# A change to a kernel

A Trainium2 kernel in raw Bass. Each change is traced through the code before it is run; then its result is given, and at the end why.

## The inputs

From the reference program:

~~~python
kernel_name = 'mk_decoder_preln_d1_seqx_r8_7b2801'
~~~

The reference program's inputs, by name, type and shape:

~~~text
x: float32 [128, 64, 128]
ctx_1024: float32 [128, 64, 128]
L0_attn_Wq: float32 [128, 128]
L0_attn_Wk: float32 [8, 128]
L0_attn_Wv: float32 [8, 128]
L0_xattn_Wi0: float32 [512, 256]
L0_xattn_Wh0: float32 [512, 128]
L0_xattn_bi0: float32 [512]
L0_xattn_bh0: float32 [512]
L0_xattn_Wi1: float32 [512, 128]
L0_xattn_Wh1: float32 [512, 128]
L0_xattn_bi1: float32 [512]
L0_xattn_bh1: float32 [512]
L0_xattn_Wq: float32 [128, 128]
L0_xattn_Wo: float32 [128, 256]
L0_xattn_bo: float32 [128]
L0_ffn_router_W: float32 [128, 8]
L0_ffn_router_b: float32 [8]
L0_ffn_W1: float32 [8, 128, 512]
L0_ffn_b1: float32 [8, 512]
L0_ffn_W2: float32 [8, 512, 128]
L0_ffn_b2: float32 [8, 128]
~~~

## The kernel

This version passes the check below. Parts that the changes do not touch are left out, as marked.

~~~python
from contextlib import ExitStack
import concourse.bass as bass
from concourse import mybir
F32 = mybir.dt.float32
# ... lines 5 to 10 stand in the diff
P = 128
B, T, D = 128, 64, 128
NPAIR = B // 2
NH, DK = 16, 8
HG = 4
EPS = 1e-5
GB = B // 2
GP = GB // 2
NE, FF = 8, 512
# ... lines 20 to 38 stand in the diff
        ones = sbp("ones", [P, P])
        pm = sbp("pm", [P, 2])
        X = sbp("X", [P, NPAIR * D])
        Xp = X[:, :].rearrange("p (n d) -> p n d", d=D)
        XA = X[:, :].rearrange("p (t b) -> p t b", b=B)
        s_const = sem("s_const")
        recurrence_ctx = ExitStack()
        def sbr(name, shape, dt=F32):
            return recurrence_ctx.enter_context(nc.sbuf_tensor(name, shape, dt))
        KH = sbr("KH", [P, 2, B * T], F16)
        VH = sbr("VH", [P, 2, NPAIR, D], F16)
        XT = sbr("XT", [P, 2, T, B], F16)
        WL = sbr("WL", [P, 20, 2, P], F16)
# ... lines 52 to 54 left out
        II = sbr("II", [P, 64])
# ... lines 56 to 60 left out
        with ExitStack() as c1:
            def sb(name, shape, dt=F32):
                return c1.enter_context(nc.sbuf_tensor(name, shape, dt))
            def ps(name, shape, dt=F32):
                return c1.enter_context(nc.psum_tensor(name, shape, dt))
# ... lines 66 to 104 left out
            with nc.Block() as block:
                @block.sync
                def _(sync):
                    sync.dma_start(CT, ctxT).then_inc(s_ctx, 16)
                    sync.dma_start(xwq_sb[:, :], xwq).then_inc(s_wo, 16)
                    sync.dma_start(wo_sb[:, :, :], woT.rearrange("(a p) n -> p a n", a=2)).then_inc(s_wo, 16)
                    sync.dma_start(bo_sb[:, :], bo.rearrange("(p a) -> p a", a=1)).then_inc(s_wo, 16)
                    sync.dma_start(Xp, x.rearrange("(n two) t d -> (two t) n d", two=2)).then_inc(s_x, 16)
                    sync.wait_ge(s_x, 16)
# ... lines 114 to 178 left out
                def _(dve):
# ... lines 180 to 198 left out
                    def step(ins):
                        nonlocal n
                        n += 1
                        ins.then_inc(v_sc, 1)
                        dve.wait_ge(v_sc, n)
# ... lines 204 to 231 left out
                    def step2(ins):
                        nonlocal n2
                        n2 += 1
                        ins.then_inc(v_b, 1)
                        dve.wait_ge(v_b, n2)
# ... lines 237 to 248 left out
                    for blk in range(20):
                        col = (S0 if blk < 12 else S1) + (8 if blk % 4 == 2 else 0)
                        dve.wait_ge(a_w, blk + 1)
                        nc.vector.scalar_tensor_tensor(WL[:, blk, 1, :], wl32[:, blk * P:(blk + 1) * P],
                                                       sc[:, col:col + 1], WL[:, blk, 0, :],
                                                       ALU.mult, ALU.subtract).then_inc(v_w, 1)
                    dve.wait_ge(a_w, 21)
                    nc.vector.scalar_tensor_tensor(WO2[:, 1, :], wo_sb[:, 1, :], sc[:, SV:SV + 1], WO2[:, 0, :],
                                                   ALU.mult, ALU.subtract).then_inc(v_w, 1)
                    for c in range(16):
                        dve.wait_ge(a_k, c + 1)
                        nc.vector.scalar_tensor_tensor(KH[:, 1, c * 512:(c + 1) * 512], psA[:, c % 2, :],
                                                       sc[:, SK:SK + 1], KH[:, 0, c * 512:(c + 1) * 512],
                                                       ALU.mult, ALU.subtract).then_inc(v_k, 1)
                        dve.wait_ge(a_v, c + 1)
                        nc.vector.scalar_tensor_tensor(
# ... lines 265 to 270 stand in the diff
            def ps(name, shape, dt=F32):
                return c2.enter_context(nc.psum_tensor(name, shape, dt))
# ... lines 273 to 278 left out
            st6 = sb("st6", [P, NPAIR, 6])
            mv = sb("mv", [P, NPAIR, 2])
            sd = sb("sd", [P, NPAIR])
            rs = sb("rs", [P, NPAIR])
            xn = sb("xn", [P, 2, D])
# ... lines 284 to 295 left out
            psT = ps("psT", [P, 2, 512])
            psO = ps("psO", [P, 512])
            s_w2 = sem("s_w2")
            v_c = sem("v_c")
            v_st = sem("v_st")
            a_sd = sem("a_sd")
            v_rs = sem("v_rs")
            v_xn = sem("v_xn")
            p_xt = sem("p_xt")
            a_xt = sem("a_xt")
# ... lines 306 to 311 left out
            v_sub = sem("v_sub")
# ... lines 313 to 323 left out
            with nc.Block() as block:
                @block.sync
                def _(sync):
                    sync.dma_start(wq_sb[:, :], wqT).then_inc(s_w2, 16)
                    sync.dma_start(wk_sb[:, :], wkT).then_inc(s_w2, 16)
                    sync.dma_start(wv_sb[:, :], wvT).then_inc(s_w2, 16)
# ... lines 330 to 385 left out
                    def two(i):
                        front(i + 1, 1)
                        scores(i + 1, 1)
                        back(i, 0)
                        front(i + 2, 0)
                        scores(i + 2, 0)
                        back(i + 1, 1)
# ... lines 393 to 421 left out
                    def two(i):
                        front(i + 1, 1)
                        back(i, 0)
                        front(i + 2, 0)
                        back(i + 1, 1)
# ... lines 427 to 433 left out
                def _(dve):
# ... lines 435 to 501 left out
                    def two(i):
                        front(i + 1, 1, at(i + 1))
                        mid(i + 1, 1)
                        back(i, 0, at(i))
                        front(i + 2, 0, at(i + 2))
                        mid(i + 2, 0)
                        back(i + 1, 1, at(i + 1))
                    two(0)
                    with dve.Fori(2, NPAIR - 2, 2) as i:
                        two(i)
                    front(NPAIR - 1, 1, at(NPAIR - 1))
# ... lines 513 to 518 stand in the diff
            st6 = sb("st6b", [P, NPAIR, 6])
            mv = sb("mvb", [P, NPAIR, 2])
            sd = sb("sdb", [P, NPAIR])
            rs = sb("rsb", [P, NPAIR])
            xn = sb("xnb", [P, 8, D])
            psX = c3.enter_context(nc.psum_tensor("psX", [P, 2, 512], F32))
            s_x1 = sem("s_x1")
            v_st = sem("v_st3")
            a_sd = sem("a_sd3")
            v_rs = sem("v_rs3")
            v_xn = sem("v_xn3")
            p_xt = sem("p_xt3")
            a_xt = sem("a_xt3")
# ... lines 532 to 534 left out
            with nc.Block() as block:
                @block.sync
                def _(sync):
                    sync.dma_start(x1_dram.rearrange("(n two) t d -> (two t) n d", two=2), Xp).then_inc(s_x1, 16)
                    sync.wait_ge(s_x1, 16)
                @block.tensor
                def _(pe):
                    for c in range(NC4):
                        if c >= 2:
                            pe.wait_ge(v_xt, c - 1)
                        for n in range(4):
                            pe.wait_ge(v_xn, 4 * c + n + 1)
                            mm = nc.tensor.transpose(psX[:, c % 2, n * P:(n + 1) * P], xn[:, (4 * c + n) % 8, :], ident[:, :])
                        mm.then_inc(p_xt, 1)
# ... lines 549 to 551 left out
                def _(act):
                    act.wait_ge(v_st3z, 1)
                    nc.scalar.activation(sd[:, :], sd[:, :], ACT.Sqrt).then_inc(a_sd, 1)
                    for c in range(NC4):
                        act.wait_ge(p_xt, c + 1)
                        nc.scalar.activation(parts(0, c), psX[:, c % 2, :].rearrange("p (b t) -> p b t", t=T),
                                             ACT.Copy, scale=S).then_inc(a_xt, 1)
                @block.vector
                def _(dve):
# ... lines 561 to 569 left out
                    dve.wait_ge(v_rs, 1)
                    for c in range(NC4 + 1):
                        if c < NC4:
                            if c >= 2:
                                dve.wait_ge(p_xt, c - 1)
                            for n in range(4 * c, 4 * c + 4):
                                nc.vector.tensor_scalar(xn[:, n % 8, :], Xp[:, n, :], mv[:, n, 0:1], rs[:, n:n + 1],
                                                        ALU.subtract, ALU.mult).then_inc(v_xn, 1)
                        if c >= 1:
                            k = c - 1
                            dve.wait_ge(a_xt, k + 1)
# ... lines 581 to 586 stand in the diff
            class Group:
                pass
            G = []
            for g in range(2):
# ... lines 591 to 594 left out
                q.gt = [sb(f"gt{l}_{t}", [P, 4, GB]) for l in range(2)]
                q.u = [sb(f"u{l}_{t}", [P, 2, GB]) for l in range(2)]
                q.c = [sb(f"c{l}_{t}", [P, GB]) for l in range(2)]
# ... lines 598 to 634 left out
                q.s_z = [sem(f"z{l}_{t}") for l in range(2)]
                q.s_tg = [sem(f"tg{l}_{t}") for l in range(2)]
                q.s_tc = [sem(f"tc{l}_{t}") for l in range(2)]
                q.s_uv = [sem(f"uv{l}_{t}") for l in range(2)]
                q.s_c = [sem(f"c{l}_{t}") for l in range(2)]
                q.s_os = [sem(f"os{l}_{t}") for l in range(2)]
                q.s_h = [sem(f"h{l}_{t}") for l in range(2)]
# ... lines 642 to 647 stand in the diff
                half(G[0], G[1], 1, 0)
                with eng.Fori(1, T - 1) as t:
                    half(G[1], G[0], t, t)
                    half(G[0], G[1], t + 1, t)
# ... lines 652 to 657 stand in the diff
                    def product(out, blk, mov, first=False):
                        for k, (w, m) in enumerate(((0, 0), (1, 0), (0, 1))):
                            mm = nc.tensor.matmul(out, WL[:, blk, w, :], mov[m], start=False, stop=False,
                                                  skip_group_check=True)
                        return mm
                    def gates(q, layer, blk, mov):
                        for j in range(4):
                            mm = product(q.z[layer][:, j * GB:(j + 1) * GB], blk + j, mov)
                        return mm
                    def bias(q, layer):
# ... lines 668 to 733 left out
                def _(act):
                    def half(L, A, lt, at):
# ... lines 736 to 758 left out
                        if A:
                            act.wait_ge(A.s_ar, at + 1)
                            wait(act, A.s_ao, at)
                            nc.scalar.activation(A.a32[:, :], A.ar[:, :], ACT.Tanh, bias=bo_sb[:, 0:1],
                                                 scale=sc[:, IV:IV + 1]).then_inc(A.s_ta, 1)
# ... lines 764 to 769 stand in the diff
                        for tile in (q.c[0], q.c[1]):
                            pool.memset(tile[:, :], 0.0).then_inc(s_zero, 1)
# ... lines 772 to 799 left out
                def _(dve):
                    dve.wait_ge(s_zero, 18)
                    def half(L, A, lt, at):
# ... lines 803 to 811 left out
                        def hidden(l):
                            dve.wait_ge(L.s_tc[l], lt + 1)
                            dve.wait_ge(L.s_os[l], lt + 1)
                            nc.vector.tensor_tensor(L.h[l][:, 0:GB, 0], L.os[l][:, :], L.tc[l][:, :],
                                                    ALU.mult).then_inc(L.s_h[l], 1)
                            nc.vector.tensor_tensor(L.h32[l][:, :], L.os[l][:, :], L.tc[l][:, :],
                                                    ALU.mult).then_inc(L.s_h32[l], 1)
                            dve.wait_ge(L.s_h32[l], lt + 1)
                            dve.wait_ge(L.s_h[l], 2 * lt + 1)
                            nc.vector.tensor_tensor(L.h[l][:, 0:GB, 1], L.h32[l][:, :], L.h[l][:, 0:GB, 0],
                                                    ALU.subtract).then_inc(L.s_h[l], 1)
# ... lines 823 to 849 left out
                        if L:
                            hidden(1)
                        if A:
                            dve.wait_ge(A.s_mx, at + 1)
                            nc.vector.tensor_reduce(A.ar[:, :].rearrange("p (n b) -> p n b", b=2), A.Mv,
                                                    AX.X, ALU.add).then_inc(A.s_ar, 1)
                        if A:
                            dve.wait_ge(A.s_ta, at + 1)
                            nc.vector.tensor_scalar(A.a[:, :, 0], A.a32[:, :], S, None, ALU.mult).then_inc(A.s_ah, 1)
                            dve.wait_ge(A.s_ah, 2 * at + 1)
                            nc.vector.scalar_tensor_tensor(A.a[:, :, 1], A.a32[:, :], S, A.a[:, :, 0],
# ... lines 861 to 1074 stand in the diff
    from concourse.bass_utils import run_bass_kernel_spmd
    g = {k: np.asarray(v) for k, v in inputs.items()}
    c = np.ascontiguousarray
    ctx = g["ctx_1024"]
    arrays = {
        "x": g["x"], "ctxT": c(ctx.transpose(2, 0, 1).reshape(D, B * T)),
        "wqT": c(g["L0_attn_Wq"].T), "wkT": c(g["L0_attn_Wk"].T), "wvT": c(g["L0_attn_Wv"].T),
        "wi0T": c(g["L0_xattn_Wi0"].T), "wh0T": c(g["L0_xattn_Wh0"].T),
        "bi0": g["L0_xattn_bi0"], "bh0": g["L0_xattn_bh0"],
        "wi1T": c(g["L0_xattn_Wi1"].T), "wh1T": c(g["L0_xattn_Wh1"].T),
# ... lines 1085 to 1091 stand in the diff
    aps = {}
    feed = {}
    for name, a in arrays.items():
        a = c(a)
# ... lines 1096 to 1101 stand in the diff
~~~

## The check

Each version is built for the chip and then run in the instruction-level simulator with its race detector on. The run must end, and the outputs must be finite and agree with the reference within bounds. A version can fail by a data race, a semaphore race, a deadlock, NaN or inf, wrong values, a read of memory that it has not written, or a refusal by the build. The simulator fills memory that was never written with NaN and refuses most reads of bytes that still belong to an earlier tile.

## Change 1, to the kernel above

~~~diff
--- before.py
+++ after.py
@@ -5,6 +5,7 @@
 F16 = mybir.dt.float16
 BF16 = mybir.dt.bfloat16
 I32 = mybir.dt.int32
+U32 = mybir.dt.uint32
 ALU = mybir.AluOpType
 ACT = mybir.ActivationFunctionType
 AX = mybir.AxisListType
@@ -20,19 +21,27 @@
 FC = FF // P
 WIDE = 512 // GP
 PAD = (WIDE - 4) // 2
-NSPLIT = 20
+NSPLIT = 28
 S = 4096.0
-NTILE = T
+NT = B * T // P + NE
 WX0, WA0, WH0, WI1, WH1 = 0, 4, 8, 12, 16
 def wait(eng, semaphore, value):
     if not (isinstance(value, int) and value <= 0):
         eng.wait_ge(semaphore, value)
-def decoder_kernel(nc, x, ctxT, ctx, wqT, wkT, wvT, wi0T, wh0T, bi0, bh0, wi1T, wh1T, bi1, bh1,
-                   xwq, woT, bo, rw, rb, w1, b1T, w2, b2, out):
+def decoder_kernel(nc, x, ctxT, wqT, wkT, wvT, wi0T, wh0T, bi0, bh0, wi1T, wh1T, bi1, bh1,
+                   xwq, woT, bo, rw, rb, w1, b1, w2, b2, out):
     x1_dram = nc.dram_tensor("x1_scratch", [B, T, D], F32, kind="Internal").ap()
+    xs_dram = nc.dram_tensor("sorted_x", [NT * P, D], F32, kind="Internal").ap()
+    ys_dram = nc.dram_tensor("sorted_y", [NT * P, D], F32, kind="Internal").ap()
     with ExitStack() as persist:
+        block_sems = []
         def sem(name):
-            return persist.enter_context(nc.semaphore(name))
+            block_sems.append(nc.alloc_semaphore(name=name))
+            return block_sems[-1]
+        def clear_semaphores():
+            nc.clear_and_free_semaphores(block_sems)
+            nc.all_engine_barrier()
+            block_sems.clear()
         def sbp(name, shape, dt=F32):
             return persist.enter_context(nc.sbuf_tensor(name, shape, dt))
         ident = sbp("ident", [P, P])
@@ -265,6 +274,7 @@
                             VH[:, 1, 4 * c:4 * c + 4, :].rearrange("p n d -> p (n d)"), psV[:, c % 2, :],
                             sc[:, SV:SV + 1], VH[:, 0, 4 * c:4 * c + 4, :].rearrange("p n d -> p (n d)"),
                             ALU.mult, ALU.subtract).then_inc(v_v, 1)
+        clear_semaphores()
         with ExitStack() as c2:
             def sb(name, shape, dt=F32):
                 return c2.enter_context(nc.sbuf_tensor(name, shape, dt))
@@ -513,6 +523,7 @@
                     mid(NPAIR - 1, 1)
                     back(NPAIR - 2, 0, at(NPAIR - 2))
                     back(NPAIR - 1, 1, at(NPAIR - 1))
+        clear_semaphores()
         with ExitStack() as c3:
             def sb(name, shape, dt=F32):
                 return c3.enter_context(nc.sbuf_tensor(name, shape, dt))
@@ -581,6 +592,7 @@
                             nc.vector.scalar_tensor_tensor(
                                 parts(1, k), psX[:, k % 2, :].rearrange("p (b t) -> p b t", t=T), S, parts(0, k),
                                 ALU.mult, ALU.subtract).then_inc(v_xt, 1)
+        clear_semaphores()
         with ExitStack() as c4:
             def sb(name, shape, dt=F32):
                 return c4.enter_context(nc.sbuf_tensor(name, shape, dt))
@@ -642,6 +654,9 @@
                 q.s_h32 = [sem(f"h32{l}_{t}") for l in range(2)]
                 G.append(q)
             s_zero = sem("s_zero")
+            zt = sb("zt", [P, 8 * D])
+            v_zt = sem("v_zt")
+            d_z = sem("d_z")
             def run_halves(half, eng):
                 half(G[0], None, 0, None)
                 half(G[1], G[0], 0, 0)
@@ -652,6 +667,13 @@
                 half(G[1], G[0], T - 1, T - 1)
                 half(None, G[1], None, T - 1)
             with nc.Block() as block:
+                @block.sync
+                def _(sync):
+                    sync.wait_ge(v_zt, 1)
+                    for k in range(NT // 8):
+                        sync.dma_start(xs_dram[k * 8 * P:(k + 1) * 8 * P, :].rearrange("(p j) d -> p (j d)", j=8),
+                                       zt[:, :]).then_inc(d_z, 16)
+                    sync.wait_ge(d_z, 16 * (NT // 8))
                 @block.tensor
                 def _(pe):
                     pe.wait_ge(s_zero, 18)
@@ -764,6 +786,7 @@
                     run_halves(half, act)
                 @block.gpsimd
                 def _(pool):
+                    pool.memset(zt[:, :], 0.0).then_inc(v_zt, 1)
                     for q in G:
                         for tile in (q.h[0], q.h[1], q.a, q.pm):
                             pool.memset(tile[:, :, :], 0.0).then_inc(s_zero, 1)
@@ -861,214 +884,348 @@
                                                            ALU.mult, ALU.subtract).then_inc(A.s_ah, 1)
                     run_halves(half, dve)
         recurrence_ctx.close()
+        clear_semaphores()
         with ExitStack() as c5:
             def sb(name, shape, dt=F32):
                 return c5.enter_context(nc.sbuf_tensor(name, shape, dt))
             def ps(name, shape, dt=F32):
                 return c5.enter_context(nc.psum_tensor(name, shape, dt))
             X2 = sb("X2", [P, T, D])
-            w1_sb = sb("w1_sb", [P, NE, FF])
-            w2_sb = sb("w2_sb", [P, NE, FC, D])
-            b1_sb = sb("b1_sb", [P, NE, FC])
-            b2_sb = sb("b2_sb", [NE, D])
+            XN = X[:, :].rearrange("p (t d) -> p t d", d=D)
+            w1_sb = sb("w1_sb", [P, NE * FF])
+            w2_sb = sb("w2_sb", [P, NE * FC * D])
+            b1_sb = sb("b1_sb", [P, NE * FF])
+            b2_sb = sb("b2_sb", [P, NE * D])
             rw_sb = sb("rw_sb", [P, NE])
             rbb = sb("rbb", [P, NE])
             wgt = sb("wgt", [P, NE])
+            upper = sb("upper", [P, P])
             st6 = sb("st6c", [P, T, 6])
             mv = sb("mvc", [P, T, 2])
             sd = sb("sdc", [P, T])
             rs = sb("rsc", [P, T])
-            xn = sb("xnc", [P, 8, D])
+            xT = sb("xTc", [P, 2, 512])
             lg = sb("lg", [P, T, NE])
             m1 = sb("m1", [P, T])
             eg = sb("eg", [P, T, NE])
-            cd = sb("cd", [P, T, NE])
-            gate = sb("gate", [P, T, NE])
-            gc = sb("gc", [P, 4 * NE])
-            gT = sb("gT", [NE, 2, 512])
-            hid = sb("hid", [P, 4, 512])
-            acc = sb("acc", [P, 2, 4, D])
-            psT = ps("psT5", [P, 2, 512])
-            psH = ps("psH", [P, 3, 512])
+            one = sb("one", [P, T, NE])
+            gate = sb("gate", [P, T])
+            tot = sb("tot", [P, T, NE])
+            cum = sb("cum", [P, NE, T])
+            onesT = sb("onesT", [P, T])
+            cnt = sb("cnt", [P, NE])
+            cnti = sb("cnti", [P, NE], I32)
+            pad = sb("pad", [P, NE])
+            end = sb("end", [P, NE])
+            slotf = sb("slotf", [P, T])
+            slot = sb("slot", [P, T], U32)
+            tilestart = sb("tilestart", [P, NT])
+            past = sb("past", [P, NT, NE])
+            tex = sb("tex", [P, NT])
+            etab = sb("etab", [P, 2, NT], I32)
+            xg = sb("xg", [P, 2, D])
+            xgT = sb("xgT", [P, 2, P])
+            hb = sb("hb", [P, 2, FF])
+            hT = sb("hT", [P, 2, FC, P])
+            ys = sb("ys", [P, 2, D])
+            psX = ps("psX5", [P, 2, 512])
+            psH = ps("psH", [P, 2, 512])
+            psHT = ps("psHT", [P, 2, 512])
             psY = ps("psY", [P, 2, 512])
-            psG = ps("psG", [P, 512])
-            names = ("s_ld s_wf s_rb v5 p5a v5x v5st a5sd v5rs v5n p5t a5t p5l v5l v5g a5g p5g a5gt "
-                     "p5h v5h p5y v5y s_out v5cst g5c").split()
-            q = {n: sem(n) for n in names}
+            psL, psU, psN = psH[:, 0, :], psH[:, 1, :], psHT[:, 0, :]
+            s_x2 = sem("s_x2")
+            s_wf = sem("s_wf")
+            p_a = sem("p_a5")
+            v_x2 = sem("v_x2")
+            v_st = sem("v_st5")
+            a_sd = sem("a_sd5")
+            v_rs = sem("v_rs5")
+            v_xn = sem("v_xn5")
+            p_t = sem("p_t5")
+            a_t = sem("a_t5")
+            p_l = sem("p_l5")
+            v_r = sem("v_r5")
+            v_one = sem("v_one")
+            v_sub = sem("v_sub5")
+            a_eg = sem("a_eg")
+            p_n = sem("p_n5")
+            v_slot = sem("v_slot")
+            g_c = sem("g_c")
+            v_c = sem("v_c5")
+            d_sc = sem("d_sc")
+            d_xg = [sem(f"d_xg{u}") for u in range(2)]
+            p_xt = sem("p_xt5")
+            a_xt = sem("a_xt5")
+            p_h = sem("p_h")
+            v_hb = sem("v_hb")
+            p_ht = sem("p_ht")
+            a_ht = sem("a_ht")
+            p_y = sem("p_y")
+            v_ys = sem("v_ys")
+            d_ys = [sem(f"d_ys{u}") for u in range(2)]
+            d_yg = [sem(f"d_yg{c}") for c in range(T // 4)]
+            v_out = sem("v_out")
+            d_out = sem("d_out")
             NCH = T // 4
+            x_rows = xs_dram.rearrange("(j p) d -> p j d", p=P)
+            y_rows = ys_dram.rearrange("(j p) d -> p j d", p=P)
             with nc.Block() as block:
                 @block.sync
                 def _(sync):
-                    sync.dma_start(X2[:, :, :], x1_dram).then_inc(q["s_ld"], 16)
-                    sync.dma_start(w1_sb[:, :, :], w1.rearrange("e p f -> p e f")).then_inc(q["s_wf"], 16)
-                    sync.dma_start(w2_sb[:, :, :, :], w2.rearrange("e (c p) n -> p e c n", p=P)).then_inc(q["s_wf"], 16)
-                    sync.dma_start(b1_sb[:, :, :], b1T).then_inc(q["s_wf"], 16)
-                    sync.dma_start(b2_sb[:, :], b2).then_inc(q["s_wf"], 16)
-                    sync.dma_start(rw_sb[:, :], rw).then_inc(q["s_wf"], 16)
-                    sync.dma_start(rbb[:, :], rb.rearrange("(a n) -> a n", a=1).broadcast_to([P, NE])).then_inc(q["s_wf"], 16)
-                    with sync.Fori(0, NCH) as c:
-                        sync.wait_ge(q["v5y"], (NE + 1) * c + NE + 1)
-                        sync.dma_start(out.rearrange("b t d -> b (t d)")[:, bass.ds(c * 512, 512)],
-                                       X2[:, :, :].rearrange("p t d -> p (t d)")[:, bass.ds(c * 512, 512)]).then_inc(q["s_out"], 16)
-                    sync.wait_ge(q["s_out"], 16 * NCH)
+                    sync.dma_start(X2[:, :, :], x1_dram).then_inc(s_x2, 16)
+                    sync.dma_start(rw_sb[:, :], rw).then_inc(s_wf, 16)
+                    sync.dma_start(rbb[:, :], rb.rearrange("(a n) -> a n", a=1).broadcast_to([P, NE])).then_inc(s_wf, 16)
+                    sync.dma_start(w1_sb[:, :].rearrange("p (e f) -> p e f", e=NE), w1.rearrange("e p f -> p e f")).then_inc(s_wf, 16)
+                    sync.dma_start(w2_sb[:, :].rearrange("p (e c n) -> p e c n", e=NE, c=FC),
+                                   w2.rearrange("e (c p) n -> p e c n", p=P)).then_inc(s_wf, 16)
+                    sync.dma_start(b1_sb[:, :], b1.rearrange("(a e) f -> a (e f)", a=1).broadcast_to([P, NE * FF])).then_inc(s_wf, 16)
+                    sync.dma_start(b2_sb[:, :], b2.rearrange("(a e) f -> a (e f)", a=1).broadcast_to([P, NE * D])).then_inc(s_wf, 16)
+                    def load(j, u):
+                        wait(sync, p_xt, j - 1)
+                        sync.dma_start(xg[:, u, :], x_rows[:, bass.ds(j, 1), :].rearrange("p j d -> p (j d)")).then_inc(d_xg[u], 16)
+                    def store(j, u):
+                        sync.wait_ge(v_ys, j + 1)
+                        sync.dma_start(y_rows[:, bass.ds(j, 1), :].rearrange("p j d -> p (j d)"), ys[:, u, :]).then_inc(d_ys[u], 16)
+                    sync.wait_ge(d_sc, 16 * T)
+                    load(0, 0)
+                    load(1, 1)
+                    def two(j):
+                        load(j + 2, 0)
+                        store(j, 0)
+                        load(j + 3, 1)
+                        store(j + 1, 1)
+                    two(0)
+                    with sync.Fori(2, NT - 3, 2) as j:
+                        two(j)
+                    store(NT - 2, 0)
+                    store(NT - 1, 1)
+                    for c in range(NCH):
+                        sync.wait_ge(v_out, 4 * c + 4)
+                        sync.dma_start(out[:, 4 * c:4 * c + 4, :], X2[:, 4 * c:4 * c + 4, :]).then_inc(d_out, 16)
+                    sync.wait_ge(d_out, 16 * NCH)
                 @block.gpsimd
                 def _(pool):
-                    pool.wait_ge(q["v5g"], 8)
-                    def chunk(c):
-                        wait(pool, q["p5g"], c)
-                        pool.tensor_copy(gc[:, :], gate[:, :, :].rearrange("p t e -> p (t e)")
-                                         [:, bass.ds(c * 4 * NE, 4 * NE)]).then_inc(q["g5c"], 1)
-                    chunk(0)
-                    with pool.Fori(1, NCH) as c:
-                        chunk(c)
-                def logits(pe, c):
-                    pe.wait_ge(q["a5t"], c + 1)
-                    for n in range(4):
-                        t = 4 * c + n
-                        mm = nc.tensor.matmul(psG[:, t * NE:(t + 1) * NE], XA[:, t, :], rw_sb[:, :],
-                                              start=True, stop=True)
-                    mm.then_inc(q["p5l"], 1)
+                    pool.memset(upper[:, :], 1.0).then_inc(g_c, 1)
+                    pool.wait_ge(g_c, 1)
+                    pool.affine_select(out=upper[:, :], in_=upper[:, :], compare_op=ALU.is_gt, fill=0.0,
+                                       base=0, pattern=[[1, P]], channel_multiplier=-1).then_inc(g_c, 1)
+                    for t in range(T):
+                        pool.wait_ge(v_slot, 1)
+                        pool.indirect_dma_start(xs_dram, bass.IndirectOffsetOnAxis(slot[:, t:t + 1], 0),
+                                                XN[:, t, :], None).then_inc(d_sc, 16)
+                    pool.wait_ge(d_sc, 16 * T)
+                    for u in range(2):
+                        pool.wait_ge(d_ys[u], 8 * NT)
+                    for t in range(T):
+                        pool.indirect_dma_start(XN[:, t, :], None, ys_dram,
+                                                bass.IndirectOffsetOnAxis(slot[:, t:t + 1], 0)).then_inc(d_yg[t // 4], 16)
                 @block.tensor
                 def _(pe):
                     for c in range(NCH):
                         if c >= 2:
-                            pe.wait_ge(q["v5x"], c - 1)
+                            pe.wait_ge(v_x2, c - 1)
                         for n in range(4):
-                            mm = nc.tensor.transpose(psT[:, c % 2, n * P:(n + 1) * P], XA[:, 4 * c + n, :], ident[:, :])
-                        mm.then_inc(q["p5a"], 1)
-                    pe.wait_ge(q["s_wf"], 96)
+                            mm = nc.tensor.transpose(psX[:, c % 2, n * P:(n + 1) * P], XA[:, 4 * c + n, :], ident[:, :])
+                        mm.then_inc(p_a, 1)
+                    pe.wait_ge(s_wf, 96)
+                    def logits(c):
+                        pe.wait_ge(a_t, c + 1)
+                        for n in range(4):
+                            t = 4 * c + n
+                            mm = nc.tensor.matmul(psL[:, t * NE:(t + 1) * NE], xT[:, c % 2, n * P:(n + 1) * P], rw_sb[:, :],
+                                                  start=True, stop=True)
+                        mm.then_inc(p_l, 1)
+                    pe.wait_ge(v_x2, NCH)
                     for c in range(NCH):
-                        pe.wait_ge(q["v5x"], NCH)
                         if c >= 2:
-                            pe.wait_ge(q["a5t"], c - 1)
+                            pe.wait_ge(a_t, c - 1)
                         for n in range(4):
-                            pe.wait_ge(q["v5n"], 4 * c + n + 1)
-                            mm = nc.tensor.transpose(psT[:, c % 2, n * P:(n + 1) * P], xn[:, (4 * c + n) % 8, :], ident[:, :])
-                        mm.then_inc(q["p5t"], 1)
+                            pe.wait_ge(v_xn, 4 * c + n + 1)
+                            mm = nc.tensor.transpose(psX[:, c % 2, n * P:(n + 1) * P], XN[:, 4 * c + n, :], ident[:, :])
+                        mm.then_inc(p_t, 1)
                         if c >= 1:
-                            logits(pe, c - 1)
-                    logits(pe, NCH - 1)
-                    pe.wait_ge(q["v5g"], 8)
-                    def chunk(c):
-                        wait(pe, q["a5gt"], c)
-                        pe.wait_ge(q["g5c"], c + 1)
-                        for n in range(4):
-                            mm = nc.tensor.transpose(psG[0:NE, n * P:(n + 1) * P], gc[:, n * NE:(n + 1) * NE], ident[:, :])
-                        mm.then_inc(q["p5g"], 1)
-                        pe.wait_ge(q["a5gt"], c + 1)
-                        wait(pe, q["v5y"], (NE + 1) * c)
-                        for n in range(4):
-                            mm = nc.tensor.matmul(psY[:, 0, n * P:(n + 1) * P], gT[:, 0, n * P:(n + 1) * P], b2_sb[:, :],
-                                                  start=True, stop=True)
-                        mm.then_inc(q["p5y"], 1)
-                        for e in range(NE):
-                            for f in range(FC):
-                                k = e * FC + f
-                                wait(pe, q["v5h"], NE * FC * c + max(0, k - 2))
-                                nc.tensor.matmul(psH[:, (k % 3), :], w1_sb[:, e, f * P:(f + 1) * P],
-                                                 X[:, bass.ds(c * 512, 512)], start=True, stop=True).then_inc(q["p5h"], 1)
-                            pe.wait_ge(q["v5h"], NE * FC * c + e * FC + FC)
-                            wait(pe, q["v5y"], (NE + 1) * c + e)
-                            for n in range(4):
-                                for f in range(FC):
-                                    mm = nc.tensor.matmul(psY[:, (e + 1) % 2, n * P:(n + 1) * P],
-                                                          hid[:, f, n * P:(n + 1) * P], w2_sb[:, e, f, :],
-                                                          start=(f == 0), stop=(f == FC - 1))
-                            mm.then_inc(q["p5y"], 1)
-                    chunk(0)
-                    with pe.Fori(1, NCH) as c:
-                        chunk(c)
+                            logits(c - 1)
+                    logits(NCH - 1)
+                    pe.wait_ge(g_c, 2)
+                    pe.wait_ge(v_one, 1)
+                    of = one[:, :, :].rearrange("p t e -> p (t e)")
+                    nc.tensor.matmul(psN, ones[:, :], of, start=True, stop=True).then_inc(p_n, 1)
+                    nc.tensor.matmul(psU, upper[:, :], of, start=True, stop=True).then_inc(p_n, 1)
+                    def turn(j, u):
+                        pe.wait_ge(d_xg[u], 8 * (j - u) + 16)
+                        wait(pe, a_xt, j - 1)
+                        nc.tensor.transpose(psX[:, u, 0:P], xg[:, u, :], ident[:, :]).then_inc(p_xt, 1)
+                    def hidden(j, u):
+                        col = pe.value_load(etab[0:1, 0, bass.ds(j, 1)], min_val=0, max_val=(NE - 1) * FF)
+                        pe.wait_ge(a_xt, j + 1)
+                        wait(pe, v_hb, j - 1)
+                        nc.tensor.matmul(psH[:, u, :], xgT[:, u, :], w1_sb[:, bass.ds(col, FF)],
+                                         start=True, stop=True).then_inc(p_h, 1)
+                    def turn_hidden(j, u):
+                        pe.wait_ge(v_hb, j + 1)
+                        wait(pe, a_ht, j - 1)
+                        for c in range(FC):
+                            mm = nc.tensor.transpose(psHT[:, u, c * P:(c + 1) * P], hb[:, u, c * P:(c + 1) * P], ident[:, :])
+                        mm.then_inc(p_ht, 1)
+                    def output(j, u):
+                        col = pe.value_load(etab[0:1, 0, bass.ds(j, 1)], min_val=0, max_val=(NE - 1) * FF)
+                        pe.wait_ge(a_ht, j + 1)
+                        wait(pe, v_ys, j - 1)
+                        for c in range(FC):
+                            mm = nc.tensor.matmul(psY[:, u, 0:P], hT[:, u, c, :], w2_sb[:, bass.ds(col + c * P, P)],
+                                                  start=(c == 0), stop=(c == FC - 1))
+                        mm.then_inc(p_y, 1)
+                    pe.wait_ge(v_slot, 2)
+                    turn(0, 0)
+                    hidden(0, 0)
+                    def step(j, u):
+                        turn(j + 1, 1 - u)
+                        turn_hidden(j, u)
+                        hidden(j + 1, 1 - u)
+                        output(j, u)
+                    step(0, 0)
+                    step(1, 1)
+                    with pe.Fori(2, NT - 3, 2) as j:
+                        step(j, 0)
+                        step(j + 1, 1)
+                    step(NT - 2, 0)
+                    turn_hidden(NT - 1, 1)
+                    output(NT - 1, 1)
                 @block.scalar
                 def _(act):
-                    act.wait_ge(q["v5st"], 2 * T + 1)
-                    nc.scalar.activation(sd[:, :], sd[:, :], ACT.Sqrt).then_inc(q["a5sd"], 1)
+                    act.wait_ge(v_st, 2 * T + 1)
+                    nc.scalar.activation(sd[:, :], sd[:, :], ACT.Sqrt).then_inc(a_sd, 1)
                     for c in range(NCH):
-                        act.wait_ge(q["p5t"], c + 1)
-                        nc.scalar.activation(X[:, c * 512:(c + 1) * 512], psT[:, c % 2, :], ACT.Copy).then_inc(q["a5t"], 1)
-                    act.wait_ge(q["v5g"], 2)
-                    nc.scalar.activation(eg[:, :, :], eg[:, :, :], ACT.Exp).then_inc(q["a5g"], 1)
-                    def chunk(c):
-                        act.wait_ge(q["p5g"], c + 1)
-                        nc.scalar.activation(gT[:, 0, :], psG[0:NE, :], ACT.Copy).then_inc(q["a5gt"], 1)
-                        for k in range(NE * FC):
-                            act.wait_ge(q["p5h"], NE * FC * c + k + 1)
-                            if k % FC == 0:
-                                wait(act, q["p5y"], (NE + 1) * c + k // FC + (1 if k else 0))
-                            nc.scalar.activation(hid[:, k % FC, :], psH[:, k % 3, :], ACT.Relu,
-                                                 bias=b1_sb[:, k // FC, k % FC:k % FC + 1]).then_inc(q["v5h"], 1)
-                    chunk(0)
-                    with act.Fori(1, NCH) as c:
-                        chunk(c)
+                        act.wait_ge(p_t, c + 1)
+                        if c >= 2:
+                            act.wait_ge(p_l, c - 1)
+                        nc.scalar.activation(xT[:, c % 2, :], psX[:, c % 2, :], ACT.Copy).then_inc(a_t, 1)
+                    act.wait_ge(v_sub, 2)
+                    nc.scalar.activation(eg[:, :, :], eg[:, :, :], ACT.Exp).then_inc(a_eg, 1)
+                    def turned(j, u):
+                        act.wait_ge(p_xt, j + 1)
+                        wait(act, p_h, j - 1)
+                        nc.scalar.activation(xgT[:, u, :], psX[:, u, 0:P], ACT.Copy).then_inc(a_xt, 1)
+                    def relu(j, u):
+                        act.wait_ge(p_ht, j + 1)
+                        wait(act, p_y, j - 1)
+                        nc.scalar.activation(hT[:, u, :, :].rearrange("p c n -> p (c n)"), psHT[:, u, :],
+                                             ACT.Relu).then_inc(a_ht, 1)
+                    turned(0, 0)
+                    def step(j, u):
+                        turned(j + 1, 1 - u)
+                        relu(j, u)
+                    step(0, 0)
+                    step(1, 1)
+                    with act.Fori(2, NT - 3, 2) as j:
+                        step(j, 0)
+                        step(j + 1, 1)
+                    step(NT - 2, 0)
+                    relu(NT - 1, 1)
                 @block.vector
                 def _(dve):
                     for e in range(NE):
-                        dve.memset(wgt[:, e:e + 1], float(NE - e)).then_inc(q["v5cst"], 1)
-                    dve.wait_ge(q["s_ld"], 16)
+                        dve.memset(wgt[:, e:e + 1], float(NE - e)).then_inc(v_c, 1)
+                    dve.memset(onesT[:, :], 1.0).then_inc(v_c, 1)
+                    dve.memset(tilestart[:, :], float(P)).then_inc(v_c, 1)
+                    dve.memset(pad[:, :], 1.0).then_inc(v_c, 1)
+                    dve.wait_ge(s_x2, 16)
                     for c in range(NCH):
-                        dve.wait_ge(q["p5a"], c + 1)
-                        nc.vector.tensor_tensor(X2[:, 4 * c:4 * c + 4, :].rearrange("p t d -> p (t d)"), psT[:, c % 2, :],
-                                                X2[:, 4 * c:4 * c + 4, :].rearrange("p t d -> p (t d)"), ALU.add).then_inc(q["v5x"], 1)
-                    dve.wait_ge(q["v5x"], NCH)
+                        dve.wait_ge(p_a, c + 1)
+                        xc = X2[:, 4 * c:4 * c + 4, :].rearrange("p t d -> p (t d)")
+                        nc.vector.tensor_tensor(xc, psX[:, c % 2, :], xc, ALU.add).then_inc(v_x2, 1)
+                    dve.wait_ge(v_x2, NCH)
                     for n in range(T):
-                        nc.vector.bn_stats(st6[:, n, :], X2[:, n, :]).then_inc(q["v5st"], 1)
+                        nc.vector.bn_stats(st6[:, n, :], X2[:, n, :]).then_inc(v_st, 1)
                     for n in range(T):
-                        dve.wait_ge(q["v5st"], n + 1)
-                        nc.vector.bn_aggr(mv[:, n, :], st6[:, n, :]).then_inc(q["v5st"], 1)
-                    dve.wait_ge(q["v5st"], 2 * T)
-                    nc.vector.tensor_scalar(sd[:, :], mv[:, :, 1], EPS, None, ALU.add).then_inc(q["v5st"], 1)
-                    dve.wait_ge(q["a5sd"], 1)
-                    nc.vector.reciprocal(rs[:, :], sd[:, :]).then_inc(q["v5rs"], 1)
-                    dve.wait_ge(q["v5rs"], 1)
-                    for c in range(NCH):
-                        if c >= 2:
-                            dve.wait_ge(q["p5t"], c - 1)
-                        for n in range(4 * c, 4 * c + 4):
-                            nc.vector.tensor_scalar(xn[:, n % 8, :], X2[:, n, :], mv[:, n, 0:1], rs[:, n:n + 1],
-                                                    ALU.subtract, ALU.mult).then_inc(q["v5n"], 1)
-                    dve.wait_ge(q["p5l"], NCH)
-                    dve.wait_ge(q["s_wf"], 96)
-                    dve.wait_ge(q["v5cst"], NE)
+                        dve.wait_ge(v_st, n + 1)
+                        nc.vector.bn_aggr(mv[:, n, :], st6[:, n, :]).then_inc(v_st, 1)
+                    dve.wait_ge(v_st, 2 * T)
+                    nc.vector.tensor_scalar(sd[:, :], mv[:, :, 1], EPS, None, ALU.add).then_inc(v_st, 1)
+                    dve.wait_ge(a_sd, 1)
+                    nc.vector.reciprocal(rs[:, :], sd[:, :]).then_inc(v_rs, 1)
+                    dve.wait_ge(v_rs, 1)
+                    for n in range(T):
+                        nc.vector.tensor_scalar(XN[:, n, :], X2[:, n, :], mv[:, n, 0:1], rs[:, n:n + 1],
+                                                ALU.subtract, ALU.mult).then_inc(v_xn, 1)
                     full = [P, T, NE]
                     k = 0
-                    def step(ins, wait=True):
+                    def step(ins):
                         nonlocal k
                         k += 1
-                        ins.then_inc(q["v5g"], 1)
-                        dve.wait_ge(q["v5g"], k)
-                    ins = nc.vector.tensor_tensor(lg[:, :, :], psG[:, :].rearrange("p (t e) -> p t e", e=NE),
-                                                  rbb[:, :].unsqueeze(1).broadcast_to(full), ALU.add)
-                    ins.then_inc(q["v5l"], 1)
-                    dve.wait_ge(q["v5l"], 1)
+                        ins.then_inc(v_r, 1)
+                        dve.wait_ge(v_r, k)
+                    dve.wait_ge(p_l, NCH)
+                    dve.wait_ge(s_wf, 96)
+                    dve.wait_ge(v_c, NE + 3)
+                    step(nc.vector.tensor_tensor(lg[:, :, :], psL.rearrange("p (t e) -> p t e", e=NE),
+                                                 rbb[:, :].unsqueeze(1).broadcast_to(full), ALU.add))
                     step(nc.vector.tensor_reduce(m1[:, :], lg[:, :, :], AX.X, ALU.max))
-                    step(nc.vector.tensor_tensor(eg[:, :, :], lg[:, :, :], m1[:, :].unsqueeze(2).broadcast_to(full), ALU.subtract))
-                    step(nc.vector.tensor_tensor(cd[:, :, :], lg[:, :, :], m1[:, :].unsqueeze(2).broadcast_to(full), ALU.is_equal))
-                    step(nc.vector.tensor_tensor(cd[:, :, :], cd[:, :, :], wgt[:, :].unsqueeze(1).broadcast_to(full), ALU.mult))
-                    step(nc.vector.tensor_reduce(m1[:, :], cd[:, :, :], AX.X, ALU.max))
-                    step(nc.vector.tensor_tensor(cd[:, :, :], cd[:, :, :], m1[:, :].unsqueeze(2).broadcast_to(full), ALU.is_equal))
-                    dve.wait_ge(q["a5g"], 1)
+                    nc.vector.tensor_tensor(eg[:, :, :], lg[:, :, :], m1[:, :].unsqueeze(2).broadcast_to(full),
+                                            ALU.subtract).then_inc(v_sub, 2)
+                    step(nc.vector.tensor_tensor(one[:, :, :], lg[:, :, :], m1[:, :].unsqueeze(2).broadcast_to(full), ALU.is_equal))
+                    step(nc.vector.tensor_tensor(one[:, :, :], one[:, :, :], wgt[:, :].unsqueeze(1).broadcast_to(full), ALU.mult))
+                    step(nc.vector.tensor_reduce(m1[:, :], one[:, :, :], AX.X, ALU.max))
+                    nc.vector.tensor_tensor(one[:, :, :], one[:, :, :], m1[:, :].unsqueeze(2).broadcast_to(full),
+                                            ALU.is_equal).then_inc(v_one, 1)
+                    dve.wait_ge(p_n, 1)
+                    step(nc.vector.tensor_copy(tot[:, :, :], psN.rearrange("p (t e) -> p t e", e=NE)))
+                    for e in range(NE - 1):
+                        nc.vector.tensor_tensor_scan(cum[:, e, :], onesT[:, :], tot[:, :, e], 0.0, ALU.mult, ALU.add).then_inc(v_c, 1)
+                    step(nc.vector.tensor_tensor_scan(cum[:, NE - 1, :], onesT[:, :], tot[:, :, NE - 1], 0.0, ALU.mult, ALU.add))
+                    dve.wait_ge(v_c, 2 * NE + 2)
+                    step(nc.vector.tensor_scalar(cnt[:, :], cum[:, :, T - 1], float(P - 1), None, ALU.add))
+                    step(nc.vector.tensor_copy(cnti[:, :], cnt[:, :]))
+                    step(nc.vector.tensor_scalar(cnti[:, :], cnti[:, :], -P, None, ALU.bitwise_and))
+                    step(nc.vector.tensor_copy(cnt[:, :], cnti[:, :]))
+                    step(nc.vector.tensor_tensor_scan(end[:, :], pad[:, :], cnt[:, :], 0.0, ALU.mult, ALU.add))
+                    step(nc.vector.tensor_tensor(pad[:, :], end[:, :], cnt[:, :], ALU.subtract))
+                    cumv = cum[:, :, :].rearrange("p e t -> p t e")
+                    step(nc.vector.tensor_tensor(tot[:, :, :], cumv, tot[:, :, :], ALU.subtract))
+                    dve.wait_ge(p_n, 2)
+                    step(nc.vector.tensor_tensor(tot[:, :, :], psU.rearrange("p (t e) -> p t e", e=NE), tot[:, :, :], ALU.add))
+                    step(nc.vector.tensor_tensor(tot[:, :, :], tot[:, :, :], pad[:, :].unsqueeze(1).broadcast_to(full), ALU.add))
+                    step(nc.vector.tensor_tensor(tot[:, :, :], tot[:, :, :], one[:, :, :], ALU.mult))
+                    step(nc.vector.tensor_reduce(slotf[:, :], tot[:, :, :], AX.X, ALU.add))
+                    nc.vector.tensor_copy(slot[:, :], slotf[:, :]).then_inc(v_slot, 1)
+                    step(nc.vector.tensor_tensor_scan(tex[:, :], ones[:, 0:NT], tilestart[:, :], -float(P), ALU.mult, ALU.add))
+                    step(nc.vector.tensor_tensor(past[:, :, :], tex[:, :].unsqueeze(2).broadcast_to([P, NT, NE]),
+                                                 end[:, :].unsqueeze(1).broadcast_to([P, NT, NE]), ALU.is_ge))
+                    step(nc.vector.tensor_reduce(tex[:, :], past[:, :, :], AX.X, ALU.add))
+                    step(nc.vector.tensor_scalar(tex[:, :], tex[:, :], float(NE - 1), None, ALU.min))
+                    step(nc.vector.tensor_scalar(etab[:, 0, :], tex[:, :], float(FF), None, ALU.mult))
+                    nc.vector.tensor_scalar(etab[:, 1, :], tex[:, :], float(D), None, ALU.mult).then_inc(v_slot, 1)
+                    dve.wait_ge(a_eg, 1)
                     step(nc.vector.tensor_reduce(m1[:, :], eg[:, :, :], AX.X, ALU.add))
-                    nc.vector.reciprocal(m1[:, :], m1[:, :]).then_inc(q["v5l"], 1)
-                    dve.wait_ge(q["v5l"], 2)
-                    step(nc.vector.tensor_tensor(gate[:, :, :], cd[:, :, :], m1[:, :].unsqueeze(2).broadcast_to(full), ALU.mult))
-                    X2f = X2[:, :, :].rearrange("p t d -> p (t d)")
-                    def chunk(c):
-                        dve.wait_ge(q["p5y"], (NE + 1) * c + 1)
-                        xc = X2f[:, bass.ds(c * 512, 512)]
-                        nc.vector.tensor_tensor(xc, psY[:, 0, :], xc, ALU.add).then_inc(q["v5y"], 1)
-                        for e in range(NE):
-                            dve.wait_ge(q["p5y"], (NE + 1) * c + e + 2)
-                            dve.wait_ge(q["v5y"], (NE + 1) * c + e + 1)
-                            for n in range(4):
-                                xt = X2f[:, bass.ds(c * 512 + n * P, P)]
-                                gcol = gate[:, :, :].rearrange("p t e -> p (t e)")[:, bass.ds(c * 4 * NE + n * NE + e, 1)]
-                                ins = nc.vector.scalar_tensor_tensor(xt, psY[:, (e + 1) % 2, n * P:(n + 1) * P], gcol, xt,
-                                                                     ALU.mult, ALU.add)
-                            ins.then_inc(q["v5y"], 1)
-                    chunk(0)
-                    with dve.Fori(1, NCH) as c:
-                        chunk(c)
-_ORDER = ["x", "ctxT", "ctx", "wqT", "wkT", "wvT", "wi0T", "wh0T", "bi0", "bh0", "wi1T", "wh1T", "bi1", "bh1",
-          "xwq", "woT", "bo", "rw", "rb", "w1", "b1T", "w2", "b2"]
+                    nc.vector.reciprocal(gate[:, :], m1[:, :]).then_inc(v_sub, 1)
+                    dve.wait_ge(v_slot, 2)
+                    def add_b1(j, u):
+                        col = dve.value_load(etab[0:1, 0, bass.ds(j, 1)], min_val=0, max_val=(NE - 1) * FF)
+                        dve.wait_ge(p_h, j + 1)
+                        wait(dve, p_ht, j - 1)
+                        nc.vector.tensor_tensor(hb[:, u, :], psH[:, u, :], b1_sb[:, bass.ds(col, FF)], ALU.add).then_inc(v_hb, 1)
+                    def add_b2(j, u):
+                        col = dve.value_load(etab[0:1, 1, bass.ds(j, 1)], min_val=0, max_val=(NE - 1) * D)
+                        dve.wait_ge(p_y, j + 1)
+                        wait(dve, d_ys[u], 8 * (j - u))
+                        nc.vector.tensor_tensor(ys[:, u, :], psY[:, u, 0:P], b2_sb[:, bass.ds(col, D)], ALU.add).then_inc(v_ys, 1)
+                    add_b1(0, 0)
+                    def step2(j, u):
+                        add_b1(j + 1, 1 - u)
+                        add_b2(j, u)
+                    step2(0, 0)
+                    step2(1, 1)
+                    with dve.Fori(2, NT - 3, 2) as j:
+                        step2(j, 0)
+                        step2(j + 1, 1)
+                    step2(NT - 2, 0)
+                    add_b2(NT - 1, 1)
+                    for t in range(T):
+                        dve.wait_ge(d_yg[t // 4], 4 * 16)
+                        if t == 0:
+                            dve.wait_ge(v_sub, 3)
+                        nc.vector.scalar_tensor_tensor(X2[:, t, :], XN[:, t, :], gate[:, t:t + 1], X2[:, t, :],
+                                                       ALU.mult, ALU.add).then_inc(v_out, 1)
 def kernel(**inputs):
     import numpy as np
     import concourse.bacc as bacc
@@ -1085,7 +1242,7 @@
         "bi1": g["L0_xattn_bi1"], "bh1": g["L0_xattn_bh1"],
         "xwq": g["L0_xattn_Wq"], "woT": c(g["L0_xattn_Wo"].T), "bo": g["L0_xattn_bo"],
         "rw": g["L0_ffn_router_W"], "rb": g["L0_ffn_router_b"],
-        "w1": g["L0_ffn_W1"], "b1T": c(g["L0_ffn_b1"].reshape(NE, FC, P).transpose(2, 0, 1)),
+        "w1": g["L0_ffn_W1"], "b1": g["L0_ffn_b1"],
         "w2": g["L0_ffn_W2"], "b2": g["L0_ffn_b2"],
     }
     nc = bacc.Bacc("TRN2", target_bir_lowering=False, num_devices=1)
@@ -1096,6 +1253,6 @@
         feed[f"in_{name}"] = a
         aps[name] = nc.dram_tensor(f"in_{name}", a.shape, mybir.dt.from_np(a.dtype), kind="ExternalInput").ap()
     o = nc.dram_tensor("out_0", [B, T, D], F32, kind="ExternalOutput").ap()
-    decoder_kernel(nc, ctx=None, out=o, **aps)
+    decoder_kernel(nc, out=o, **aps)
     r = run_bass_kernel_spmd(nc, [feed], core_ids=[0])
     return r.results[0]["out_0"]
~~~

### Trace

1. Hunks in order.
 - Constants: `U32`; `NSPLIT` 20→28; `NT = 8192/128 + 8 = 72`.
 - Signature loses `ctx` and takes `b1`. DRAM `xs_dram` and `ys_dram` hold 9216 rows each.
 - `sem` now allocates into `block_sems`; `clear_semaphores()` follows each of the first four blocks.
 - Recurrence block: `zt` (4096 bytes a partition), `v_zt`, `d_z`, a sync body that zeroes `xs_dram`, and one Pool memset.
 - Last block rewritten: routing into sorted slots, scatter, 72 tiles with one expert each, gather, gated add. PSUM: `psX`, `psH`, `psHT`, `psY`, two banks each.
 - Host side: `b1` replaces `b1T`, and `ctx` is dropped from the call.

2. Space in the last block. X, X2 are 32768 each; w1, w2, b1 are 16384 each; b2, xT, hb, hT are 4096 each; the rest is about 20 KiB. The sum is near 150 KiB, below roughly 208. PSUM is 8 banks of 8. For the recurrence block the total cannot be formed, since lines are left out; growth is 4 KiB.

3. Semaphore clearing. Could a cleared semaphore still be awaited? In printed blocks, later waits name newly created semaphores (`v_st3`, `v_rs3`, `v_st5`). `s_const` is cleared after the first block, and no printed line of a later block waits on it. `nc.Block()` ends before each clear, and a barrier follows. Omitted waits cannot be judged. The use of `NSPLIT` is also left out.

4. Zero fill. `pool.memset(zt...)` raises `v_zt`; sync waits 1, then issues 9 DMAs of 1024 rows, covering 9216. Each destination reads `(p j) d -> p (j d)` with 128×1024 elements, matching `zt`. `sync.wait_ge(d_z, 144)` holds the block open until all landed. The scatter in the next block therefore follows the zeros, and padding rows are finite. `s_zero` still counts 18.

5. Residual and norm. Does writing `XN` over X spoil `XA`? `dve.wait_ge(v_x2, NCH)` needs all 16 adds, each after `p_a`, so every transpose of `XA` is done. For `psX`, the first loop waits `v_x2 ≥ c-1`; the second starts after `v_x2 ≥ 16` and then waits `a_t ≥ c-1`. `xT[c%2]` is rewritten after `p_l ≥ c-1`, that is, after logits c-2. These reuses are ordered.

6. Routing values. `one` is the first-max indicator through `wgt`, as before. The affine select keeps i-p > 0, so `upper` as the stationary operand yields the count over lower partitions. `psN` gives totals per (t,e) on all partitions. The scan gives inclusive sums over t; subtracting `tot` makes them exclusive. `cnt+127` masked by -128 rounds up; `pad` serves as ones for the scan into `end`, then becomes `end - cnt`. Adding start, earlier t and lower partitions gives unique slots. Padded rows total at most 8192 + 8·127 = 9208, below 9216.

7. Counts here. `v_c`: 8 + 3 = 11 = `NE + 3`; seven scans make 18 = `2*NE + 2`. `v_sub` goes to 2, then 3 for `gate`. Is `m1` overwritten while the eg subtraction, which has no wait, reads it? It is earlier in VectorE's queue, and the Trainium skill's PSUM page states that VectorE's queue is strict FIFO; two stepped instructions, each awaited at completion, separate it from the reduce. The last read of `m1` by `one` is closed by `v_one`, then PE, then `dve.wait_ge(p_n, 1)`.

8. Integer mask: `tensor_scalar(cnti, cnti, -P, None, ALU.bitwise_and)` is int32 in and out. The Trainium skill on DVE operands says raw-bit mode passes an immediate as a raw 32-bit pattern, so an integer -128 is 0xFFFFFF80. How the builder encodes the Python int is not printed; that remains a small risk.

9. Tile table. The scan starts at -128 and adds 128: 0, 128, …, 9088. Counting `end ≤ tile start` gives the expert, capped at 7. Column e·512 suits both `w1_sb` (e, f) and `w2_sb` (e, c, n), because FC·D = 512; the maximum 3584 + 512 = 4096 fits. `b2_sb` uses e·128. PE and DVE wait `v_slot ≥ 2` before any `value_load`.

10. Scatter. Pool waits `v_slot ≥ 1`, which depends on `p_l`, hence all `v_xn`. Sync waits `d_sc ≥ 1024`, the total of 64 DMAs, before any load. Slots never repeat.

11. Pipeline trips. Load 0 and 1 have no wait; load 2 waits `p_xt ≥ 1`, load 71 waits 70 (tile 69). `turn(2)` waits `d_xg[0] ≥ 32`, two loads. `psX[u]` reuse: `turn(2)` waits `a_xt ≥ 1`. `hidden(2)`: `v_hb ≥ 1`. `turn_hidden(2)`: `a_ht ≥ 1`. `output(2)`: `v_ys ≥ 1`. ACT: `xgT` waits `p_h ≥ j-1`, `hT` waits `p_y ≥ j-1`. DVE: `hb` waits `p_ht ≥ j-1`; `ys[0]` at j=2 waits `d_ys[0] ≥ 16`, the store of tile 0. At j=70 the wait is 560 = 35 stores.

12. Loop ends. `Fori(2, 69, 2)` runs 2..68, so steps reach 69; step 70 and the tail for 71 follow on PE, ACT and DVE. Sync loads reach 71 in trip 68, then stores 70 and 71. A cycle? `turn(j+1)` needs load j+1, issued in the preceding sync trip before the store that awaits tile j. `add_b1(j+1)` needs `hidden(j+1)`, which itself waits `a_xt ≥ j+2` and `v_hb ≥ j` and stands behind `turn_hidden(j)`, which waits `v_hb ≥ j+1` and `a_ht ≥ j-1`. The chain always moves.

13. PSUM changeover. `psL`, `psU` and `psN` are read by DVE before `v_slot` reaches 2, and `turn(0)` starts after that. `logits(15)` waited `a_t ≥ 16`, freeing `psX`. Different engines thus do not share a bank unordered.

14. Gather and output. Pool waits `d_sc` and `d_ys[u] ≥ 576 = 36·16`, so all `ys_dram` rows exist and `XN` has been read out. Each `d_yg` receives four DMAs and is awaited only at 64. Output waits `v_out ≥ 4c+4`; `d_out` ends at 256. Weights: six DMAs, `s_wf ≥ 96`. Gate 1/sum(exp) multiplies y with b2 included, as the removed code did.

15. No failure was found in printed lines. The riskiest new access is the gather into `XN` from `ys_dram`, closed by `pool.wait_ge(d_ys[u], 8 * NT)` after the `d_sc` wait. Residual risk lies in unseen waits across the clears, `NSPLIT`, and the integer immediate. The forecast is a pass.

Verdict before the run: it passes the check (chance of passing: 77 in 100).

### Result

The version passed the check.

## Why change 1 passed

A near version failed with a semaphore race:

~~~text
SemaphoreRace: DVE (I-5664) waits for semaphore $132 d_yg0 >= 16, which can be met by Pool (I-4067) (incremented it to 16) and also by Pool (I-4091) (incremented it to 32): on hardware the wait may pass after either.
~~~

From that version to this one:

~~~diff
--- before.py
+++ after.py
@@ -964,5 +964,5 @@
             v_ys = sem("v_ys")
             d_ys = [sem(f"d_ys{u}") for u in range(2)]
-            d_yg = [sem(f"d_yg{k}") for k in range(8)]
+            d_yg = [sem(f"d_yg{c}") for c in range(T // 4)]
             v_out = sem("v_out")
             d_out = sem("d_out")
@@ -1019,5 +1019,5 @@
                     for t in range(T):
                         pool.indirect_dma_start(XN[:, t, :], None, ys_dram,
-                                                bass.IndirectOffsetOnAxis(slot[:, t:t + 1], 0)).then_inc(d_yg[t % 8], 16)
+                                                bass.IndirectOffsetOnAxis(slot[:, t:t + 1], 0)).then_inc(d_yg[t // 4], 16)
                 @block.tensor
                 def _(pe):
@@ -1222,5 +1222,5 @@
                     add_b2(NT - 1, 1)
                     for t in range(T):
-                        dve.wait_ge(d_yg[t % 8], 16 * (t // 8 + 1))
+                        dve.wait_ge(d_yg[t // 4], 4 * 16)
                         if t == 0:
                             dve.wait_ge(v_sub, 3)
~~~

The place most likely to break is the gather. Pool issues 64 calls of `pool.indirect_dma_start(XN[:, t, :], None, ys_dram, ...)` with no wait between them, so many can be in flight at once.

The passing version gives each group of four its own semaphore, `.then_inc(d_yg[t // 4], 16)`. VectorE waits only for `dve.wait_ge(d_yg[t // 4], 4 * 16)`. That is 64, everything the semaphore ever receives, so no subset of the four transfers can meet the wait.

The near version spread 64 gathers over 8 semaphores by `t % 8`, eight on each, and waited for partial counts, `16 * (t // 8 + 1)`. The message names `d_yg0 >= 16`, met by Pool I-4067 or by I-4091. These are likely the gathers of `t = 0` and `t = 8`. The count does not identify which row landed.

The rule comes from the message and from the Trainium skill's page on DMA, which says that increments of two in-flight DMAs on one semaphore can mix, and that one semaphore per in-flight slot is needed.

In the tile loop partial counts are safe because issue is gated: `load` waits `p_xt`, and `add_b2` waits `d_ys[u]` before the next store to that slot can go. Behaviour on a chip was not run.

The trace in hindsight. The forecast was right. Step 14 decided it: each `d_yg` gets four DMAs and is awaited only at 64. It gave no reason why a smaller wait would fail, and step 15 named the gather as the riskiest access but rested it on the `d_ys` wait, not on the `d_yg` counts.

Step 12 is false in "issued in the preceding sync trip": for odd j it is the same trip, since load 2 and `store(1)` both stand in `two(0)`. Load j+1 still comes before store j, so no cycle follows.

Other counts hold: 9208, 144, 1024, 560, 576 and 256. Step 3 rested on left-out waits, and the integer immediate of step 8 was open; the pass settles both for the simulator only.

To carry over. When several DMAs that nothing orders increment one semaphore, check that each wait asks for the whole sum of the increments that can be in flight, since a partial count does not say which transfer landed.
